# A change to a kernel

A Trainium2 kernel in raw Bass. Each change is traced through the code before it is run; then its result is given, and at the end why.

## The inputs

From the reference program:

~~~python
kernel_name = 'mk_conv_seq_d2_conv_nchw512_r2_399a17'
~~~

The reference program's inputs, by name, type and shape:

~~~text
x: float32 [16, 256, 32, 32]
L0_conv_theta_w: float32 [32, 256]
L0_conv_phi_w: float32 [32, 256]
L0_conv_g_w: float32 [128, 256]
L0_conv_o_w: float32 [256, 128]
L0_conv_gamma: float32 []
L1_conv_inhibition_filter: float32 [27]
~~~

## The kernel

This version passes the check below. Parts that the changes do not touch are left out, as marked.

~~~python
from contextlib import ExitStack
import concourse.bass as bass
from concourse import mybir
ALU = mybir.AluOpType
ACT = mybir.ActivationFunctionType
AXIS = mybir.AxisListType
F32 = mybir.dt.float32
F32R = mybir.dt.float32r
P = 128
def attention_then_channel_filter(nc, x, proj_wT, o_w, gamma, ring, out):
    B, C, HW = x.shape
    CG = o_w.shape[1]
    K = (proj_wT.shape[1] - CG) // 2
    SIDE = 32
    M = HW // 4
    CT = C // P
    MT = M // P
    HALF = HW // 2
    NT = HALF // P
    MH = M // 2
    R_SHIFT = 3 * K
    SHIFT_ROWS = 2 * 2 * NT
    K_AUG = R_SHIFT + SHIFT_ROWS
    SQUARE = 32
    REACH = 13
    K_EDGE = 3 * 2 * REACH
    EDGE_LOADS = 3 * 2 * 16
    assert HW == SIDE * SIDE and C == 2 * P and CG == P and K == 32 and HALF == 512
    PAIRS = B // 2
    x_v = x.rearrange("b (t p) n -> b p t n", p=P)
    out_v = out.rearrange("b (t p) n -> b p t n", p=P)
    with ExitStack() as ctx:
        def sb(name, shape, dt=F32):
            return ctx.enter_context(nc.sbuf_tensor(name, shape, dt))
        def sem(name):
            return ctx.enter_context(nc.semaphore(name))
# ... lines 37 to 61 left out
        phi_aug = sb("phi_aug", [P, 2, M], F32R)
        thetaphi = sb("thetaphi", [2 * K, 2, HALF])
        thetaphi_rest = sb("thetaphi_rest", [2 * K, 2, HALF])
        phi_pool = sb("phi_pool", [K, M])
# ... lines 66 to 77 left out
        psX = ctx.enter_context(nc.psum_tensor("psX", [P, 2, HALF], F32))
        psZ = ctx.enter_context(nc.psum_tensor("psZ", [P, 2, HALF], F32))
        psY = ctx.enter_context(nc.psum_tensor("psY", [P, 2, HALF], F32))
        psV = ctx.enter_context(nc.psum_tensor("psV", [P, 2, HALF], F32))
# ... lines 82 to 119 left out
        x0_hi_ready = [[sem(f"x0_hi_ready{h}{t}") for t in range(CT)] for h in range(2)]
        x0_lo_ready = [[sem(f"x0_lo_ready{h}{t}") for t in range(CT)] for h in range(2)]
        phi0_pooled = sem("phi0_pooled")
        phi0_hi_ready = [sem("phi0_hi_ready0"), sem("phi0_hi_ready1")]
        phi0_copied = [sem("phi0_copied0"), sem("phi0_copied1")]
        phi0_lo_ready = sem("phi0_lo_ready")
        scores0_done = sem("scores0_done")
        neg_max0_ready = sem("neg_max0_ready")
        shift_parts_zeroed = sem("shift_parts_zeroed")
        ln_sum0_ready = sem("ln_sum0_ready")
        shift0_ready = sem("shift0_ready")
        shift0_hi_ready = sem("shift0_hi_ready")
        shift0_parts_ready = sem("shift0_parts_ready")
        shift0_rows_done = sem("shift0_rows_done")
        x_loaded = [[sem(f"x_loaded{h}{par}") for par in range(2)] for h in range(2)]
        x_hi_ready = [sem("x_hi_ready0"), sem("x_hi_ready1")]
        x_lo_ready = [sem("x_lo_ready0"), sem("x_lo_ready1")]
        x_edge_loaded = [sem("x_edge_loaded0"), sem("x_edge_loaded1")]
        thetaphi_done = sem("thetaphi_done")
        thetaphi_rest_ready = sem("thetaphi_rest_ready")
        thetaphi_summed = sem("thetaphi_summed")
        theta_hi_ready = sem("theta_hi_ready")
        theta_copied = sem("theta_copied")
        theta_lo_ready = sem("theta_lo_ready")
        phi_pooled = sem("phi_pooled")
        phi_hi_ready = sem("phi_hi_ready")
        phi_ready = sem("phi_ready")
        g_done = sem("g_done")
        g_pooled = sem("g_pooled")
        gT_done = sem("gT_done")
        gT_hi_ready = sem("gT_hi_ready")
        gT_lo_ready = sem("gT_lo_ready")
        o_in_done = sem("o_in_done")
        o_in_hi_ready = [sem("o_in_hi_ready0"), sem("o_in_hi_ready1")]
        o_in_lo_ready = [sem("o_in_lo_ready0"), sem("o_in_lo_ready1")]
        scores_done = sem("scores_done")
        neg_max_ready = sem("neg_max_ready")
        exp_sum_ready = sem("exp_sum_ready")
        ln_sum_ready = sem("ln_sum_ready")
        shift_ready = sem("shift_ready")
        shift_hi_ready = sem("shift_hi_ready")
        shift_parts_ready = sem("shift_parts_ready")
        shift_rows_done = sem("shift_rows_done")
        shift_turned = sem("shift_turned")
        shift_rows_ready = sem("shift_rows_ready")
        scoresT_done = sem("scoresT_done")
# ... lines 166 to 172 left out
        def backwards(t, f):
            return band_rev[:, t, (1 - f) * P:(2 - f) * P][:, ::-1]
        def diagonal(tile):
            return bass.AP(tensor=tile, offset=0, ap=[[CT * C, P], [C + P, CT], [1, P]])
        block = ctx.enter_context(nc.Block())
        def upto(per_image, i, par, within):
            return i * (2 * per_image) + (par * per_image + within)
        def from_second(per_image, i, par, within):
            return upto(per_image, i, par, within) - per_image
        def following(i, par):
            return (i, 1) if par == 0 else (i + 1, 0)
        def preceding(i, par):
            return (i - 1, 1) if par == 0 else (i, 0)
        def over_images(engine, image):
            image(0, 0)
            image(0, 1)
            with engine.Fori(1, PAIRS - 1) as i:
                image(i, 0)
                image(i, 1)
            image(PAIRS - 1, 0)
            image(PAIRS - 1, 1)
        def is_number(i):
            return isinstance(i, int)
        def has_next(i, par):
            return not (is_number(i) and i == PAIRS - 1 and par == 1)
        def has_next_but_one(i, par):
            return not (is_number(i) and i == PAIRS - 1)
        def is_last(i, par):
            return not has_next(i, par)
        def is_first(i, par):
            return is_number(i) and i == 0 and par == 0
        def is_second(i, par):
            return is_number(i) and i == 0 and par == 1
        def thetaphi_bank(i, par, h):
            if is_first(i, par):
                return turn_ps[0] if h == 0 else tp_g_o_in_ps
            if is_second(i, par):
                return tp_g_o_in_ps if h == 0 else tp_g_o_in_ps
            return tp_g_o_in_ps
        def g_bank(i, par, h):
            if is_first(i, par):
                return turn_ps[0] if h == 0 else turn_ps[1]
            if is_second(i, par):
                return turn_ps[0] if h == 0 else turn_ps[0]
            return g_out_ps if h == 0 else tp_g_o_in_ps
        def gT_bank(i, par):
            if is_first(i, par):
                return g_out_ps[:, 0:M]
            return turn_ps[par][:, 0:M]
        def o_in_bank(i, par, h):
            if is_last(i, par):
                return scores_ps[h][:, 0, :]
            if h == 0:
                return g_out_ps if is_first(i, par) else turn_ps[1 - par]
            return tp_g_o_in_ps
        def out_bank(i, par, h, f):
            if h == 0:
                if f == 0:
                    return turn_ps[par]
                return turn_ps[1] if is_first(i, par) else g_out_ps
            if f == 1:
                return turn_ps[1 - par]
            return tp_g_o_in_ps if is_last(i, par) else g_out_ps
        @block.sync
        def _(sp):
            def load_half(i, par, h):
                cols = slice(h * HALF, (h + 1) * HALF)
                sp.dma_start(x_raw[:, par, :, cols], x_v[2 * i + par][:, :, cols]).then_inc(x_loaded[h][par], 16)
            def load(i, par):
                for h in range(2):
                    load_half(i, par, h)
# ... lines 244 to 257 left out
            def stack_edges(dst, loaded, parts, first=0):
                for n, part in enumerate(parts, first):
                    for e, rows in enumerate((slice(0, REACH), slice(P - REACH, P))):
                        row = (2 * n + e) * REACH
                        sp.dma_start(dst[row:row + REACH].bitcast(F32), part[rows].bitcast(F32)).then_inc(loaded, 16)
            def x_edges(i, par):
                for h in range(2):
                    sp.wait_ge(x_lo_ready[h], from_second(1, i, par, 1))
                stack_edges(x_edge[:, par], x_edge_loaded[par], (x_hi[:, par], x_hi[:, par], x_lo[:, par]))
            def image0():
# ... lines 268 to 271 left out
                for h in range(2):
                    for t in range(CT):
                        sp.wait_ge(x0_lo_ready[h][t], 1)
                stack_edges(x_edge[:, 0], x_edge_loaded[0], (x_lo[:, 0],), 2)
                sp.wait_ge(x0_lo_ready[0][0], 1)
                sp.wait_ge(x0_lo_ready[0][1], 1)
                sp.wait_ge(thetaphi_done, 1)
                load_half(1, 0, 0)
                sp.wait_ge(x0_lo_ready[1][0], 1)
                sp.wait_ge(x0_lo_ready[1][1], 1)
                sp.wait_ge(thetaphi_done, 2)
                load_half(1, 0, 1)
                x_edges(0, 1)
            def store(i, par):
                for h in range(2):
                    for f in range(CT):
                        sp.wait_ge(out_evacuated[h][f], upto(1, i, par, 1))
                sp.dma_start(out_v[2 * i + par], y[:, par]).then_inc(y_stored[par], 16)
            def image(i, par):
# ... lines 291 to 293 left out
                if has_next_but_one(i, par):
                    for h in range(2):
                        sp.wait_ge(x_lo_ready[h], from_second(1, i, par, 1))
                    load(i + 1, par)
                store(*preceding(i, par))
                if has_next(i, par):
                    x_edges(*following(i, par))
                else:
                    for h, f in ((0, 0), (0, 1), (1, 0)):
                        cols = slice(h * HALF, (h + 1) * HALF)
                        sp.wait_ge(out_evacuated[h][f], upto(1, i, par, 1))
                        sp.dma_start(out_v[2 * i + par][:, f, cols], y[:, par, f, cols]).then_inc(y_stored[par], 16)
            over_images(sp, image)
            sp.wait_ge(y_stored[0], 16 * PAIRS)
            sp.wait_ge(y_stored[1], 16 * (PAIRS - 1 + 4))
        @block.gpsimd
        def _(pool):
            nc.gpsimd.memset(ident[:], 0.0).then_inc(ident_zeroed, 1)
            pool.wait_ge(ident_zeroed, 1)
            nc.gpsimd.affine_select(out=ident[:], in_=ident[:], compare_op=ALU.not_equal, fill=1.0, base=0,
                                    pattern=[[-1, P]], channel_multiplier=1).then_inc(ident_ready, 1)
            def own_tiles():
                first = own_tile[0:SHIFT_ROWS]
                nc.gpsimd.memset(first, 1.0).then_inc(own_tile_ready, 1)
                pool.wait_ge(own_tile_ready, 1)
                nc.gpsimd.affine_select(out=first, in_=first, compare_op=ALU.is_ge, fill=0.0, base=0,
                                        pattern=[[-2, 2 * NT]], channel_multiplier=1).then_inc(own_tile_ready, 1)
                pool.wait_ge(own_tile_ready, 2)
                nc.gpsimd.affine_select(out=first, in_=first, compare_op=ALU.is_ge, fill=0.0, base=1,
                                        pattern=[[2, 2 * NT]], channel_multiplier=-1).then_inc(own_tile_ready, 1)
                pool.wait_ge(own_tile_ready, 3)
            def x0_low(h, t):
                cols = slice(h * HALF, (h + 1) * HALF)
                pool.wait_ge(x0_hi_ready[h][t], 1)
                nc.gpsimd.tensor_tensor(x_lo[:, 0, t, cols], x_raw[:, 0, t, cols],
                                        x_hi[:, 0, t, cols].bitcast(F32), ALU.subtract).then_inc(x0_lo_ready[h][t], 1)
            def band_diagonal():
                pool.wait_ge(band_loaded, CT * 16)
                pool.wait_ge(ident_ready, 1)
                for f in range(CT):
                    last = nc.gpsimd.tensor_tensor(band[:, f, f * P:(f + 1) * P], backwards(f, f), ident[:], ALU.add)
                last.then_inc(band_diagonal_ready, 1)
            def band_rest():
                pool.wait_ge(band_loaded, CT * 16)
                for f in range(CT):
                    last = nc.gpsimd.tensor_copy(band[:, f, (1 - f) * P:(2 - f) * P], backwards(f, 1 - f))
                last.then_inc(band_rest_ready, 1)
            def band_high():
                pool.wait_ge(band_diagonal_ready, 1)
                nc.gpsimd.tensor_copy(diagonal(band_hi), diagonal(band)).then_inc(band_hi_ready, 1)
            def band_low():
                pool.wait_ge(band_hi_ready, 1)
                nc.gpsimd.tensor_tensor(diagonal(band_lo), diagonal(band), diagonal(band_hi).bitcast(F32),
                                        ALU.subtract).then_inc(band_lo_ready, 1)
            def edge_weights():
                pool.wait_ge(edge_w_loaded, EDGE_LOADS)
                rows = 2 * REACH
                edge = edge_w[:, :].rearrange("q (t c) -> q t c", c=P)
                nc.gpsimd.tensor_copy(edge, edge_raw[:, :, ::-1]).then_inc(edge_w_hi_ready, 1)
                pool.wait_ge(edge_w_hi_ready, 1)
                nc.gpsimd.tensor_tensor(edge[0:rows], edge_raw[0:rows, :, ::-1], edge[0:rows].bitcast(F32),
                                        ALU.subtract).then_inc(edge_w_ready, 1)
            def x_low(i, par, h):
                cols = slice(h * HALF, (h + 1) * HALF)
                pool.wait_ge(x_hi_ready[h], from_second(1, i, par, 1))
                nc.gpsimd.tensor_tensor(x_lo[:, par, :, cols], x_raw[:, par, :, cols],
                                        x_hi[:, par, :, cols].bitcast(F32), ALU.subtract).then_inc(x_lo_ready[h], 1)
            def prob_low(i, par, h):
                pool.wait_ge(prob_hi_ready, upto(2, i, par, h + 1))
                pool.wait_ge(prob_ready, upto(2, i, par, h + 1))
                nc.gpsimd.tensor_tensor(prob_lo[:, h], prob[:, h], prob_hi[:, h].bitcast(F32),
                                        ALU.subtract).then_inc(prob_lo_ready, 1)
            own_tiles()
            x0_low(1, 1)
            pool.wait_ge(phi0_lo_ready, 2)
            pool.wait_ge(phi0_copied[0], 1)
            pool.wait_ge(phi0_copied[1], 1)
            x_low(0, 1, 0)
            band_diagonal()
            band_high()
            band_rest()
            x_low(0, 1, 1)
            band_low()
            edge_weights()
            prob_low(0, 0, 0)
            prob_low(0, 0, 1)
            x_low(1, 0, 0)
            x_low(1, 0, 1)
            def image(i, par):
                if is_first(i, par):
                    return
                if has_next(i, par):
                    for h in range(2):
                        pool.wait_ge(theta_lo_ready, upto(2, *following(i, par), h + 1))
                        prob_low(i, par, h)
                if has_next_but_one(i, par):
                    for h in range(2):
                        x_low(i + 1, par, h)
            over_images(pool, image)
        @block.scalar
        def _(act):
            w_v = proj_wT.rearrange("(t p) k -> p t k", p=P)
            act.dma_start(proj_raw[:, :, 0:2 * K], w_v[:, :, 0:2 * K]).then_inc(tp_w_loaded, 16)
            act.dma_start(proj_raw[:, :, 2 * K:2 * K + CG], w_v[:, :, 2 * K:2 * K + CG]).then_inc(g_w_loaded, 16)
            nc.scalar.preload_act_table_set("natural_log_exp_and_others")
            def x_high(i, par, h):
                cols = slice(h * HALF, (h + 1) * HALF)
                act.wait_ge(x_loaded[h][par], 16 * (i + par))
                if not is_second(i, par):
                    act.wait_ge(x_used[h], upto(2, i, par, -2))
                nc.scalar.copy(x_hi[:, par, :, cols], x_raw[:, par, :, cols]).then_inc(x_hi_ready[h], 1)
            def take_thetaphi_rest(i, par, h):
                act.wait_ge(thetaphi_done, upto(2, i, par, h + 1))
                nc.scalar.copy(thetaphi_rest[:, h, :], thetaphi_bank(i, par, h)[2 * K:4 * K, :]).then_inc(thetaphi_rest_ready, 1)
            def theta_high(i, par, h):
                act.wait_ge(thetaphi_summed, from_second(2, i, par, h + 1))
                nc.scalar.copy(theta_aug[0:K, par, h * HALF:(h + 1) * HALF], thetaphi[0:K, h, :]).then_inc(theta_hi_ready, 1)
            def theta_copy(i, par, h):
                if is_second(i, par):
                    act.wait_ge(thetaphi_summed, from_second(2, i, par, h + 1))
                nc.scalar.copy(theta_aug[K:2 * K, par, h * HALF:(h + 1) * HALF], thetaphi[0:K, h, :]).then_inc(theta_copied, 1)
            def exp_sums(i, par, h):
                act.wait_ge(neg_max_ready, from_second(2, i, par, h + 1))
                tiles = scores_ps[h][:, :, :].rearrange("p a (b m) -> p (a b) m", m=M)
                for t in range(NT):
                    col = h * NT + t
                    last = nc.scalar.activation(tiles[:, t, :], tiles[:, t, :], ACT.Exp,
                                                bias=neg_max[:, col:col + 1], accum_out=exp_sum[:, col:col + 1])
                last.then_inc(exp_sum_ready, 1)
            def ln_sums(i, par):
                act.wait_ge(exp_sum_ready, upto(2, i, par, 2))
                nc.scalar.activation(ln_sum_ps, exp_sum[:], ACT.Ln).then_inc(ln_sum_ready, 1)
            def probabilities(i, par, h):
                if is_first(i, par):
                    act.wait_ge(scoresT_done, h + 1)
                nc.scalar.activation(prob[:, h], scores_ps[h][:, :, :], ACT.Exp).then_inc(prob_ready, 1)
            def probabilities_high(i, par, h):
                act.wait_ge(scoresT_done, upto(2, i, par, h + 1))
                nc.scalar.activation(prob_hi[:, h], scores_ps[h][:, :, :], ACT.Exp).then_inc(prob_hi_ready, 1)
            def gT_high(i, par):
                act.wait_ge(gT_done, upto(1, i, par, 1))
                nc.scalar.copy(gT_hi[:], gT_bank(i, par).rearrange("p (t c) -> p t c", t=MT)).then_inc(gT_hi_ready, 1)
            def o_in_high(i, par, h):
                act.wait_ge(o_in_done, upto(2, i, par, h + 1))
                nc.scalar.copy(o_in_hi[:, h], o_in_bank(i, par, h)).then_inc(o_in_hi_ready[h], 1)
            def out_of_psum(i, par, h, f):
                act.wait_ge(out_done[h][f], upto(1, i, par, 1))
                if not (is_number(i) and i == 0):
                    act.wait_ge(y_stored[par], 16 * i)
                nc.scalar.copy(y[:, par, f, h * HALF:(h + 1) * HALF], out_bank(i, par, h, f)).then_inc(out_evacuated[h][f], 1)
            def x0_high(h, t):
                cols = slice(h * HALF, (h + 1) * HALF)
                act.wait_ge(x0_loaded[h][t], 16)
                nc.scalar.copy(x_hi[:, 0, t, cols], x_raw[:, 0, t, cols]).then_inc(x0_hi_ready[h][t], 1)
            def g_weights_high():
                act.wait_ge(g_w_loaded, 16)
                nc.scalar.copy(g_hi_w[:], g_raw).then_inc(g_w_hi_ready, 1)
            def tp_weights_high():
                act.wait_ge(tp_w_loaded, 16)
                nc.scalar.copy(tp_w[:, :, 0:2], tp_raw).then_inc(proj_w_hi_ready, 1)
            def phi0_copy(h):
                cols = slice(h * MH, (h + 1) * MH)
                act.wait_ge(phi0_pooled, h + 1)
                nc.scalar.copy(phi_aug[2 * K:3 * K, 0, cols], phi_pool[:, cols]).then_inc(phi0_copied[h], 1)
            def theta0_high(h):
                act.wait_ge(thetaphi_done, h + 1)
                nc.scalar.copy(theta_aug[0:K, 0, h * HALF:(h + 1) * HALF], thetaphi_bank(0, 0, h)[0:K, :]).then_inc(theta_hi_ready, 1)
            def theta0_copy(h):
                cols = slice(h * HALF, (h + 1) * HALF)
                act.wait_ge(theta_hi_ready, h + 1)
                nc.scalar.copy(theta_aug[K:2 * K, 0, cols], theta_aug[0:K, 0, cols].bitcast(F32)).then_inc(theta_copied, 1)
            def exp_sums0(pair):
                act.wait_ge(neg_max0_ready, min(pair + 1, 3))
                tiles = scores_ps[pair // 2][:, pair % 2, :].rearrange("p (b m) -> p b m", m=M)
                for t in range(2):
                    col = 2 * pair + t
                    last = nc.scalar.activation(tiles[:, t, :], tiles[:, t, :], ACT.Exp,
                                                bias=neg_max[:, col:col + 1], accum_out=exp_sum[:, col:col + 1])
                if pair % 2 == 1:
                    last.then_inc(exp_sum_ready, 1)
            def ln_sums0(h):
                act.wait_ge(exp_sum_ready, h + 1)
                nc.scalar.activation(first_ln_sum_ps[h], exp_sum[:, h * NT:(h + 1) * NT], ACT.Ln).then_inc(ln_sum0_ready, 1)
            tp_weights_high()
# ... lines 478 to 484 left out
            theta0_high(1)
            phi0_copy(1)
            theta0_copy(1)
            x_high(0, 1, 1)
            exp_sums0(0)
            exp_sums0(1)
            ln_sums0(0)
            take_thetaphi_rest(0, 1, 0)
            exp_sums0(2)
            exp_sums0(3)
            ln_sums0(1)
            gT_high(0, 0)
            probabilities_high(0, 0, 0)
            probabilities(0, 0, 0)
            take_thetaphi_rest(0, 1, 1)
            theta_copy(0, 1, 0)
            theta_high(0, 1, 0)
            probabilities_high(0, 0, 1)
            theta_high(0, 1, 1)
            o_in_high(0, 0, 0)
            probabilities(0, 0, 1)
            theta_copy(0, 1, 1)
            x_high(1, 0, 0)
            exp_sums(0, 1, 0)
            exp_sums(0, 1, 1)
            ln_sums(0, 1)
            x_high(1, 0, 1)
            out_of_psum(0, 0, 1, 1)
            take_thetaphi_rest(1, 0, 0)
            def image(i, par):
                ni, npar = following(i, par)
                if is_first(i, par):
                    return
                gT_high(i, par)
                probabilities_high(i, par, 0)
                if has_next(i, par):
                    theta_high(ni, npar, 0)
                probabilities(i, par, 0)
                if has_next(i, par):
# ... lines 524 to 527 left out
                probabilities(i, par, 1)
                if not has_next(i, par):
                    for h in range(2):
                        o_in_high(i, par, h)
                    for h in range(2):
                        out_of_psum(i, par, h, 1)
                    act.wait_ge(out_evacuated[1][1], upto(1, i, par, 1))
                    act.dma_start(out_v[2 * i + par][:, 1, HALF:HW], y[:, par, 1, HALF:HW]).then_inc(y_stored[par], 16)
                    return
                for h in range(2):
# ... lines 538 to 552 left out
        def _(dve):
            nc.vector.memset(idle_operand[:].bitcast(F32), 0.0).then_inc(idle_operand_ready, 1)
            nc.vector.memset(phi_aug[R_SHIFT:P, :, :].bitcast(F32), 1.0).then_inc(phi_ones_ready, 1)
            nc.vector.memset(shift_parts[:].bitcast(F32), 0.0).then_inc(shift_parts_zeroed, 1)
            def round_ident():
                dve.wait_ge(ident_ready, 1)
                nc.vector.tensor_copy(ident_r[:], ident[:]).then_inc(ident_r_ready, 1)
            def tp_weights_low():
                dve.wait_ge(proj_w_hi_ready, 1)
                nc.vector.tensor_tensor(tp_w[:, :, 2:4], tp_raw, tp_w[:, :, 0:2].bitcast(F32),
                                        ALU.subtract).then_inc(proj_w_ready, 1)
            def pool2(dst, src):
                return nc.vector.tensor_reduce(dst.rearrange("p (r c) -> p r c", c=SIDE // 2),
                                               src.rearrange("p (r a c b) -> p r c a b", a=2, b=2, c=SIDE // 2),
                                               AXIS.XY, ALU.max)
            def sum_thetaphi(i, par, h):
                dve.wait_ge(thetaphi_rest_ready, from_second(2, i, par, h + 1))
                nc.vector.tensor_tensor(thetaphi[:, h, :], thetaphi_bank(i, par, h)[0:2 * K, :], thetaphi_rest[:, h, :],
                                        ALU.add).then_inc(thetaphi_summed, 1)
            def theta_low(i, par, h):
                cols = slice(h * HALF, (h + 1) * HALF)
                dve.wait_ge(theta_hi_ready, upto(2, i, par, h + 1))
                nc.vector.tensor_tensor(theta_aug[2 * K:3 * K, par, cols], thetaphi[0:K, h, :],
                                        theta_aug[0:K, par, cols].bitcast(F32), ALU.subtract).then_inc(theta_lo_ready, 1)
            def pool_phi(i, par, h):
                dve.wait_ge(thetaphi_summed, from_second(2, i, par, h + 1))
                if is_second(i, par) and h == 0:
                    for half in range(2):
                        dve.wait_ge(phi0_hi_ready[half], 1)
                        dve.wait_ge(phi0_copied[half], 1)
                pool2(phi_pool[:, h * MH:(h + 1) * MH], thetaphi[K:2 * K, h, :]).then_inc(phi_pooled, 1)
            def split_phi(i, par):
                dve.wait_ge(phi_pooled, from_second(2, i, par, 2))
                for rows in (slice(0, K), slice(2 * K, 3 * K)):
                    nc.vector.tensor_copy(phi_aug[rows, par, :], phi_pool[:]).then_inc(phi_hi_ready, 1)
                dve.wait_ge(phi_hi_ready, from_second(2, i, par, 2))
                nc.vector.tensor_tensor(phi_aug[K:2 * K, par, :], phi_pool[:], phi_aug[0:K, par, :].bitcast(F32),
                                        ALU.subtract).then_inc(phi_ready, 1)
            def pool_g(i, par, h):
                if is_second(i, par) and h == 0:
                    dve.wait_ge(gT_done, 1)
                dve.wait_ge(g_done, upto(2, i, par, h + 1))
                pool2(g_pool[:, h * MH:(h + 1) * MH], g_bank(i, par, h)).then_inc(g_pooled, 1)
            def gT_low(i, par):
                dve.wait_ge(gT_hi_ready, upto(1, i, par, 1))
                nc.vector.tensor_tensor(gT_lo[:], gT_bank(i, par).rearrange("p (t c) -> p t c", t=MT),
                                        gT_hi[:].bitcast(F32), ALU.subtract).then_inc(gT_lo_ready, 1)
            def o_in_high(i, par, h):
                dve.wait_ge(o_in_done, upto(2, i, par, h + 1))
                nc.vector.tensor_copy(o_in_hi[:, h], o_in_bank(i, par, h)).then_inc(o_in_hi_ready[h], 1)
            def o_in_low(i, par, h):
                dve.wait_ge(o_in_hi_ready[h], upto(1, i, par, 1))
                nc.vector.tensor_tensor(o_in_lo[:, h], o_in_bank(i, par, h), o_in_hi[:, h].bitcast(F32),
                                        ALU.subtract).then_inc(o_in_lo_ready[h], 1)
            def out_of_psum(i, par, h, f):
                dve.wait_ge(out_done[h][f], upto(1, i, par, 1))
                if not (is_number(i) and i == 0):
                    dve.wait_ge(y_stored[par], 16 * i)
                nc.vector.tensor_copy(y[:, par, f, h * HALF:(h + 1) * HALF], out_bank(i, par, h, f)).then_inc(out_evacuated[h][f], 1)
            def prob_low(i, par, h):
                dve.wait_ge(prob_hi_ready, upto(2, i, par, h + 1))
                dve.wait_ge(prob_ready, upto(2, i, par, h + 1))
                nc.vector.tensor_tensor(prob_lo[:, h], prob[:, h], prob_hi[:, h].bitcast(F32),
                                        ALU.subtract).then_inc(prob_lo_ready, 1)
            def maxima(i, par, h):
                dve.wait_ge(scores_done, from_second(2, i, par, h + 1))
                tiles = scores_ps[h][:, :, :].rearrange("p a (b m) -> p (a b) m", m=M)
                nc.vector.tensor_reduce(neg_max[:, h * NT:(h + 1) * NT], tiles, AXIS.X, ALU.max,
                                        negate=True).then_inc(neg_max_ready, 1)
            def shifts(i, par):
                dve.wait_ge(ln_sum_ready, from_second(1, i, par, 1))
                nc.vector.tensor_tensor(shift_sum_ps, neg_max[:], ln_sum_ps, ALU.subtract).then_inc(shift_ready, 1)
                dve.wait_ge(shift_ready, from_second(1, i, par, 1))
                nc.vector.tensor_copy(shift_parts[:, 0:2 * NT, 0], shift_sum_ps).then_inc(shift_hi_ready, 1)
                dve.wait_ge(shift_hi_ready, from_second(1, i, par, 1))
                nc.vector.tensor_tensor(shift_parts[:, 0:2 * NT, 1], shift_sum_ps, shift_parts[:, 0:2 * NT, 0].bitcast(F32),
                                        ALU.subtract).then_inc(shift_parts_ready, 1)
            def own_rows(tiles):
                return own_tile[0:SHIFT_ROWS, tiles].rearrange("r (t o) -> r t o", o=1).broadcast_to([SHIFT_ROWS, NT, P])
            def shift_rows(i, par, h):
                dve.wait_ge(shift_rows_done, from_second(1, i, par, 1))
                row = shift_ps[:, :].rearrange("q (o n) -> q o n", o=1).broadcast_to([SHIFT_ROWS, NT, P])
                rows = theta_aug[R_SHIFT:K_AUG, par, :].rearrange("q (t n) -> q t n", n=P)
                tiles = slice(h * NT, (h + 1) * NT)
                nc.vector.tensor_tensor(rows[:, tiles, :], row, own_rows(tiles), ALU.mult).then_inc(shift_rows_ready, 1)
            def turned(i, par):
                return from_second(1, i, par, 0)
            def turn_shifts(i, par):
                parts = shift_parts[:, :, :].rearrange("p t s -> p (t s)").bitcast(F32)
                dve.wait_ge(shift_parts_ready, from_second(1, i, par, 1))
                for q in range(0, P, SQUARE):
                    last = nc.vector.transpose(shift_turned_ps[0:SQUARE, q:q + SQUARE], parts[q:q + SQUARE, :])
                last.then_inc(shift_turned, 1)
            def spread_shifts(i, par, h):
                tiles = slice(h * NT, (h + 1) * NT)
                rows = theta_aug[R_SHIFT:K_AUG, par, :].rearrange("r (t n) -> r t n", n=P)
                dve.wait_ge(shift_turned, turned(i, par))
                row = shift_turned_ps[0:SHIFT_ROWS, :].rearrange("r (o n) -> r o n", o=1).broadcast_to([SHIFT_ROWS, NT, P])
                nc.vector.tensor_tensor(rows[:, tiles, :], row, own_rows(tiles), ALU.mult).then_inc(shift_rows_ready, 1)
            def x0_high(h, t):
                cols = slice(h * HALF, (h + 1) * HALF)
                dve.wait_ge(x0_loaded[h][t], 16)
                nc.vector.tensor_copy(x_hi[:, 0, t, cols], x_raw[:, 0, t, cols]).then_inc(x0_hi_ready[h][t], 1)
            def x0_low(h, t):
                cols = slice(h * HALF, (h + 1) * HALF)
                dve.wait_ge(x0_hi_ready[h][t], 1)
                nc.vector.tensor_tensor(x_lo[:, 0, t, cols], x_raw[:, 0, t, cols],
                                        x_hi[:, 0, t, cols].bitcast(F32), ALU.subtract).then_inc(x0_lo_ready[h][t], 1)
            def g_weights_low():
                dve.wait_ge(g_w_hi_ready, 1)
                nc.vector.tensor_tensor(g_lo_w[:], g_raw, g_hi_w[:].bitcast(F32), ALU.subtract).then_inc(g_w_ready, 1)
            def phi0_high(h):
                cols = slice(h * MH, (h + 1) * MH)
                dve.wait_ge(phi0_pooled, h + 1)
                nc.vector.tensor_copy(phi_aug[0:K, 0, cols], phi_pool[:, cols]).then_inc(phi0_hi_ready[h], 1)
            def phi0_copy(h):
                cols = slice(h * MH, (h + 1) * MH)
                dve.wait_ge(phi0_pooled, h + 1)
                nc.vector.tensor_copy(phi_aug[2 * K:3 * K, 0, cols], phi_pool[:, cols]).then_inc(phi0_copied[h], 1)
            def pool_phi0(h):
                dve.wait_ge(thetaphi_done, h + 1)
                pool2(phi_pool[:, h * MH:(h + 1) * MH], thetaphi_bank(0, 0, h)[K:2 * K, :]).then_inc(phi0_pooled, 1)
            def theta0_low(h):
                cols = slice(h * HALF, (h + 1) * HALF)
                dve.wait_ge(theta_hi_ready, h + 1)
                nc.vector.tensor_tensor(theta_aug[2 * K:3 * K, 0, cols], thetaphi_bank(0, 0, h)[0:K, :],
                                        theta_aug[0:K, 0, cols].bitcast(F32), ALU.subtract).then_inc(theta_lo_ready, 1)
            def phi0_low(h):
                cols = slice(h * MH, (h + 1) * MH)
                dve.wait_ge(phi0_hi_ready[h], 1)
                nc.vector.tensor_tensor(phi_aug[K:2 * K, 0, cols], phi_pool[:, cols], phi_aug[0:K, 0, cols].bitcast(F32),
                                        ALU.subtract).then_inc(phi0_lo_ready, 1)
            def maxima0(scores, first, end):
                dve.wait_ge(scores0_done, min(end // 2, 3))
                tiles = scores.rearrange("p (b m) -> p b m", m=M) if end - first == 2 else scores[:, :, :].rearrange("p a (b m) -> p (a b) m", m=M)
                nc.vector.tensor_reduce(neg_max[:, first:end], tiles, AXIS.X, ALU.max,
                                        negate=True).then_inc(neg_max0_ready, 1)
            def shifts0(h):
                tiles = slice(h * NT, (h + 1) * NT)
                dve.wait_ge(ln_sum0_ready, h + 1)
                nc.vector.tensor_tensor(first_shift_sum_ps[h], neg_max[:, tiles], first_ln_sum_ps[h],
                                        ALU.subtract).then_inc(shift0_ready, 1)
                dve.wait_ge(shift0_ready, h + 1)
                if h == 0:
                    dve.wait_ge(shift_parts_zeroed, 1)
                else:
                    dve.wait_ge(shift0_rows_done, 1)
                nc.vector.tensor_copy(shift_parts[:, tiles, 0], first_shift_sum_ps[h]).then_inc(shift0_hi_ready, 1)
# ... lines 701 to 703 left out
            def shift_rows0(h):
                if h == 0:
                    dve.wait_ge(own_tile_ready, 3)
                dve.wait_ge(shift0_rows_done, h + 1)
                row = first_shift_ps[h].rearrange("q (o n) -> q o n", o=1).broadcast_to([SHIFT_ROWS, NT, P])
                rows = theta_aug[R_SHIFT:K_AUG, 0, :].rearrange("q (t n) -> q t n", n=P)
                tiles = slice(h * NT, (h + 1) * NT)
                nc.vector.tensor_tensor(rows[:, tiles, :], row, own_rows(tiles),
                                        ALU.mult).then_inc(shift_rows_ready, 1)
            def w2_high():
                dve.wait_ge(w2_done, 1)
                dve.wait_ge(gamma_loaded, 16)
                nc.vector.tensor_scalar(w2_hi[:], w2_ps, gamma_sb[:, 0:1], None, ALU.mult).then_inc(w2_hi_ready, 1)
            def w2_low():
                dve.wait_ge(w2_hi_ready, 1)
                nc.vector.scalar_tensor_tensor(w2_lo[:], w2_ps, gamma_sb[:, 0:1], w2_hi[:].bitcast(F32),
                                               ALU.mult, ALU.subtract).then_inc(w2_ready, 1)
            tp_weights_low()
            x0_high(0, 0)
            round_ident()
            x0_low(0, 0)
            x0_low(0, 1)
            g_weights_low()
            x0_low(1, 0)
            pool_phi0(0)
            theta0_low(0)
            phi0_high(0)
            phi0_copy(0)
            phi0_low(0)
            pool_phi0(1)
            phi0_high(1)
            phi0_low(1)
            theta0_low(1)
            maxima0(psX[:, 0, :], 0, 2)
            pool_g(0, 0, 0)
            maxima0(psX[:, 1, :], 2, 4)
            pool_g(0, 0, 1)
            maxima0(psZ, 4, 8)
            shifts0(0)
            sum_thetaphi(0, 1, 0)
            shift_rows0(0)
            pool_g(0, 1, 0)
            shifts0(1)
            w2_high()
            pool_phi(0, 1, 0)
            shift_rows0(1)
# ... lines 750 to 804 left out
        def _(pe):
            def three(dst, w_parts, v_parts, first, last):
                (wh, wl), (vh, vl) = w_parts, v_parts
                nc.tensor.matmul(dst, wh, vh, start=first, stop=False)
                nc.tensor.matmul(dst, wh, vl, start=False, stop=False)
                return nc.tensor.matmul(dst, wl, vh, start=False, stop=last)
            def x_parts(par, t, h):
                cols = slice(h * HALF, (h + 1) * HALF)
                return x_hi[:, par, t, cols], x_lo[:, par, t, cols]
            def theta_phi(i, par, h):
# ... lines 815 to 818 left out
                else:
                    pe.wait_ge(thetaphi_summed, from_second(2, i, par, 1))
                cols = slice(h * HALF, (h + 1) * HALF)
                for part, ready in ((x_hi, x_hi_ready), (x_lo, x_lo_ready)):
                    for t in range(CT):
                        if t == 0:
                            pe.wait_ge(ready[h], from_second(1, i, par, 1))
                        last = nc.tensor.matmul(thetaphi_bank(i, par, h), tp_w[:, t].rearrange("p a k -> p (a k)"),
                                                part[:, par, t, cols], start=part is x_hi and t == 0,
                                                stop=part is x_lo and t == CT - 1)
                last.then_inc(thetaphi_done, 1)
            def g_projection(i, par, h):
                if is_second(i, par):
                    pe.wait_ge(g_w_ready, 1)
                elif h == 0:
                    pe.wait_ge(out_evacuated[1][0], upto(1, i, par, -1))
                else:
                    pe.wait_ge(thetaphi_summed, from_second(2, i, par, 2))
                pe.wait_ge(x_lo_ready[h], from_second(1, i, par, 1))
                for t in range(CT):
                    last = three(g_bank(i, par, h), (g_hi_w[:, t, :], g_lo_w[:, t, :]), x_parts(par, t, h), t == 0, t == CT - 1)
                last.then_inc(g_done, 1)
            def g_transposed(i, par):
                if is_first(i, par):
                    pe.wait_ge(ident_r_ready, 1)
                elif not is_second(i, par):
                    pe.wait_ge(out_evacuated[1][1], upto(1, i, par, 0))
                pe.wait_ge(g_pooled, upto(2, i, par, 2))
                for t in range(MT):
                    tile = slice(t * P, (t + 1) * P)
                    last = nc.tensor.transpose(gT_bank(i, par)[:, tile], g_pool[:, tile], ident[:])
                last.then_inc(gT_done, 1)
            def scores(i, par, h):
                pe.wait_ge(theta_lo_ready, upto(2, i, par, h + 1))
                pe.wait_ge(theta_copied, upto(2, i, par, h + 1))
                pe.wait_ge(phi_ready, from_second(1, i, par, 1))
                if is_second(i, par):
                    pe.wait_ge(prob_hi_ready, h + 1)
                pe.wait_ge(prob_ready, upto(2, i, par, h - 1))
                tiles = scores_ps[h][:, :, :].rearrange("p a (b m) -> p (a b) m", m=M)
                for t in range(NT):
                    n0 = h * HALF + t * P
                    last = nc.tensor.matmul(tiles[:, t, :], theta_aug[0:R_SHIFT, par, n0:n0 + P],
                                            phi_aug[0:R_SHIFT, par, :], start=True, stop=True)
                last.then_inc(scores_done, 1)
            def shifts_to_rows(i, par):
                pe.wait_ge(shift_parts_ready, from_second(1, i, par, 1))
                nc.tensor.matmul(shift_ps, shift_parts[:, 0:2 * NT, :].rearrange("p t s -> p (t s)"), ident_r[:],
                                 start=True, stop=True).then_inc(shift_rows_done, 1)
            def scores_transposed(i, par, h):
                if is_first(i, par):
                    pe.wait_ge(phi_ones_ready, 1)
                pe.wait_ge(shift_rows_ready, upto(2, i, par, h + 1))
                for t in range(MT):
                    last = nc.tensor.matmul(scores_ps[h][:, t, :], phi_aug[0:K_AUG, par, t * P:(t + 1) * P],
                                            theta_aug[0:K_AUG, par, h * HALF:(h + 1) * HALF], start=True, stop=True)
                last.then_inc(scoresT_done, 1)
            def filter_x(i, par, h, f):
                if is_first(i, par):
                    pe.wait_ge(x0_lo_ready[h][f], 1)
                elif (h, f) == (0, 0):
                    pe.wait_ge(gT_lo_ready, upto(1, i, par, 1))
# ... lines 881 to 902 left out
            def attention_input_high(i, par, h):
# ... lines 904 to 909 left out
                pe.wait_ge(gT_lo_ready, upto(1, i, par, 1))
                pe.wait_ge(prob_ready if is_last(i, par) else prob_hi_ready, upto(2, i, par, h + 1))
                for t in range(MT):
                    for g_part in (gT_hi, gT_lo):
                        nc.tensor.matmul(o_in_bank(i, par, h), g_part[:, t, :], prob_hi[:, h, t, :],
                                         start=t == 0 and g_part is gT_hi, stop=False)
            def attention_input_low(i, par, h):
                pe.wait_ge(prob_lo_ready, upto(2, i, par, h + 1))
                for t in range(MT):
                    last = nc.tensor.matmul(o_in_bank(i, par, h), gT_hi[:, t, :], prob_lo[:, h, t, :],
                                            start=False, stop=t == MT - 1)
                last.then_inc(o_in_done, 1)
            def add_high_attention(i, par, h, f):
                cols = slice(f * P, (f + 1) * P)
                if is_first(i, par) and h == 0:
                    pe.wait_ge(w2_ready, 1)
                pe.wait_ge(o_in_hi_ready[h], upto(1, i, par, 1))
                for w2_part in (w2_hi, w2_lo):
                    nc.tensor.matmul(out_bank(i, par, h, f), w2_part[:, cols], o_in_hi[:, h, :], start=False, stop=False)
            def add_low_attention(i, par, h, f):
                cols = slice(f * P, (f + 1) * P)
                pe.wait_ge(o_in_lo_ready[h], upto(1, i, par, 1))
                nc.tensor.matmul(out_bank(i, par, h, f), w2_hi[:, cols], o_in_lo[:, h, :],
                                 start=False, stop=True).then_inc(out_done[h][f], 1)
            def idle_matmuls(count, bank):
                for _ in range(count):
                    nc.tensor.matmul(bank, idle_operand[:, 0:P], idle_operand[:, :], start=True, stop=True)
            def theta_phi0(h, t):
                pe.wait_ge(tp_w_loaded, 16)
                pe.wait_ge(x0_loaded[h][t], 16)
                last = nc.tensor.matmul(thetaphi_bank(0, 0, h)[0:2 * K, :], proj_raw[:, t, 0:2 * K], x_raw[:, 0, t, h * HALF:(h + 1) * HALF],
                                        start=t == 0, stop=t == CT - 1)
                if t == CT - 1:
                    last.then_inc(thetaphi_done, 1)
            def g0_high_weights(h):
                pe.wait_ge(g_w_hi_ready, 1)
                for t in range(CT):
                    pe.wait_ge(x0_lo_ready[h][t], 1)
                    high, low = x_parts(0, t, h)
                    nc.tensor.matmul(g_bank(0, 0, h), g_hi_w[:, t, :], high, start=t == 0, stop=False)
                    nc.tensor.matmul(g_bank(0, 0, h), g_hi_w[:, t, :], low, start=False, stop=False)
            def g0_low_weights(h):
                pe.wait_ge(g_w_ready, 1)
                for t in range(CT):
                    last = nc.tensor.matmul(g_bank(0, 0, h), g_lo_w[:, t, :], x_parts(0, t, h)[0], start=False, stop=t == CT - 1)
                last.then_inc(g_done, 1)
            def scores0(first, end):
                h = first // NT
                pe.wait_ge(theta_lo_ready, h + 1)
                pe.wait_ge(theta_copied, h + 1)
                pe.wait_ge(phi0_copied[0], 1)
                pe.wait_ge(phi0_copied[1], 1)
                pe.wait_ge(phi0_lo_ready, 2)
                tiles = scores_ps[h][:, :, :].rearrange("p a (b m) -> p (a b) m", m=M)
                for t in range(first, end):
                    last = nc.tensor.matmul(tiles[:, t % NT, :], theta_aug[0:R_SHIFT, 0, t * P:(t + 1) * P],
                                            phi_aug[0:R_SHIFT, 0, :], start=True, stop=True)
                last.then_inc(scores0_done, 1)
            def fold_weights():
                pe.wait_ge(o_loaded, 16)
                pe.wait_ge(band_diagonal_ready, 1)
                pe.wait_ge(band_rest_ready, 1)
                for t in range(CT):
                    last = nc.tensor.matmul(w2_ps, o_sb[:, t, :], band[:, t, :], start=t == 0, stop=t == CT - 1)
                last.then_inc(w2_done, 1)
            def shifts_to_rows0(h):
                pe.wait_ge(ident_r_ready, 1)
                pe.wait_ge(shift0_parts_ready, h + 1)
                nc.tensor.matmul(first_shift_ps[h], shift_parts[:, 0:2 * NT, :].rearrange("p t s -> p (t s)"), ident_r[:],
                                 start=True, stop=True).then_inc(shift0_rows_done, 1)
# ... lines 980 to 985 left out
            pe.wait_ge(theta_lo_ready, 1)
            pe.wait_ge(phi0_pooled, 1)
            g0_high_weights(0)
            g0_low_weights(0)
# ... lines 990 to 994 left out
            pe.wait_ge(theta_lo_ready, 2)
            pe.wait_ge(phi0_pooled, 2)
            theta_phi(0, 1, 0)
            pe.wait_ge(g_pooled, 1)
# ... lines 999 to 1089 left out
def kernel(x, L0_conv_theta_w, L0_conv_phi_w, L0_conv_g_w, L0_conv_o_w, L0_conv_gamma, L1_conv_inhibition_filter):
# ... lines 1091 to 1094 left out
    B, C, H, W = x.shape
# ... lines 1096 to 1111 left out
    aps = [nc.dram_tensor(name, a.shape, mybir.dt.from_np(a.dtype), kind="ExternalInput").ap()
           for name, a in arrays.items()]
    out = nc.dram_tensor("out", (B, C, H * W), F32, kind="ExternalOutput").ap()
# ... lines 1115 to 1118 left out
~~~

## The check

Each version is built for the chip and then run in the instruction-level simulator with its race detector on. The run must end, and the outputs must be finite and agree with the reference within bounds. A version can fail by a data race, a semaphore race, a deadlock, NaN or inf, wrong values, a read of memory that it has not written, or a refusal by the build. The simulator fills memory that was never written with NaN and refuses most reads of bytes that still belong to an earlier tile.

## Change 1, to the kernel above

~~~diff
--- before.py
+++ after.py
@@ -144,6 +144,7 @@
         phi_pooled = sem("phi_pooled")
         phi_hi_ready = sem("phi_hi_ready")
         phi_ready = sem("phi_ready")
+        phi1_copied = sem("phi1_copied")
         g_done = sem("g_done")
         g_pooled = sem("g_pooled")
         gT_done = sem("gT_done")
@@ -327,6 +328,11 @@
                 pool.wait_ge(x0_hi_ready[h][t], 1)
                 nc.gpsimd.tensor_tensor(x_lo[:, 0, t, cols], x_raw[:, 0, t, cols],
                                         x_hi[:, 0, t, cols].bitcast(F32), ALU.subtract).then_inc(x0_lo_ready[h][t], 1)
+            def phi0_copy(h):
+                cols = slice(h * MH, (h + 1) * MH)
+                pool.wait_ge(phi0_pooled, h + 1)
+                pool.wait_ge(x0_lo_ready[1][1], 1)
+                nc.gpsimd.tensor_copy(phi_aug[2 * K:3 * K, 0, cols], phi_pool[:, cols]).then_inc(phi0_copied[h], 1)
             def band_diagonal():
                 pool.wait_ge(band_loaded, CT * 16)
                 pool.wait_ge(ident_ready, 1)
@@ -365,6 +371,7 @@
                                         ALU.subtract).then_inc(prob_lo_ready, 1)
             own_tiles()
             x0_low(1, 1)
+            phi0_copy(0)
             pool.wait_ge(phi0_lo_ready, 2)
             pool.wait_ge(phi0_copied[0], 1)
             pool.wait_ge(phi0_copied[1], 1)
@@ -451,6 +458,9 @@
             def tp_weights_high():
                 act.wait_ge(tp_w_loaded, 16)
                 nc.scalar.copy(tp_w[:, :, 0:2], tp_raw).then_inc(proj_w_hi_ready, 1)
+            def phi1_copy():
+                act.wait_ge(phi_pooled, 2)
+                nc.scalar.copy(phi_aug[2 * K:3 * K, 1, :], phi_pool[:]).then_inc(phi1_copied, 1)
             def phi0_copy(h):
                 cols = slice(h * MH, (h + 1) * MH)
                 act.wait_ge(phi0_pooled, h + 1)
@@ -502,6 +512,7 @@
             probabilities_high(0, 0, 1)
             theta_high(0, 1, 1)
             o_in_high(0, 0, 0)
+            phi1_copy()
             probabilities(0, 0, 1)
             theta_copy(0, 1, 1)
             x_high(1, 0, 0)
@@ -580,12 +591,18 @@
                     for half in range(2):
                         dve.wait_ge(phi0_hi_ready[half], 1)
                         dve.wait_ge(phi0_copied[half], 1)
+                if not (is_number(i) and i == 0) and h == 0:
+                    dve.wait_ge(phi1_copied, 1)
                 pool2(phi_pool[:, h * MH:(h + 1) * MH], thetaphi[K:2 * K, h, :]).then_inc(phi_pooled, 1)
             def split_phi(i, par):
                 dve.wait_ge(phi_pooled, from_second(2, i, par, 2))
-                for rows in (slice(0, K), slice(2 * K, 3 * K)):
-                    nc.vector.tensor_copy(phi_aug[rows, par, :], phi_pool[:]).then_inc(phi_hi_ready, 1)
-                dve.wait_ge(phi_hi_ready, from_second(2, i, par, 2))
+                if is_second(i, par):
+                    nc.vector.tensor_copy(phi_aug[0:K, par, :], phi_pool[:]).then_inc(phi_hi_ready, 1)
+                    dve.wait_ge(phi_hi_ready, 1)
+                else:
+                    for rows in (slice(0, K), slice(2 * K, 3 * K)):
+                        nc.vector.tensor_copy(phi_aug[rows, par, :], phi_pool[:]).then_inc(phi_hi_ready, 1)
+                    dve.wait_ge(phi_hi_ready, from_second(2, i, par, 1))
                 nc.vector.tensor_tensor(phi_aug[K:2 * K, par, :], phi_pool[:], phi_aug[0:K, par, :].bitcast(F32),
                                         ALU.subtract).then_inc(phi_ready, 1)
             def pool_g(i, par, h):
@@ -665,10 +682,6 @@
                 cols = slice(h * MH, (h + 1) * MH)
                 dve.wait_ge(phi0_pooled, h + 1)
                 nc.vector.tensor_copy(phi_aug[0:K, 0, cols], phi_pool[:, cols]).then_inc(phi0_hi_ready[h], 1)
-            def phi0_copy(h):
-                cols = slice(h * MH, (h + 1) * MH)
-                dve.wait_ge(phi0_pooled, h + 1)
-                nc.vector.tensor_copy(phi_aug[2 * K:3 * K, 0, cols], phi_pool[:, cols]).then_inc(phi0_copied[h], 1)
             def pool_phi0(h):
                 dve.wait_ge(thetaphi_done, h + 1)
                 pool2(phi_pool[:, h * MH:(h + 1) * MH], thetaphi_bank(0, 0, h)[K:2 * K, :]).then_inc(phi0_pooled, 1)
@@ -728,7 +741,6 @@
             pool_phi0(0)
             theta0_low(0)
             phi0_high(0)
-            phi0_copy(0)
             phi0_low(0)
             pool_phi0(1)
             phi0_high(1)
@@ -853,6 +865,7 @@
                 pe.wait_ge(theta_copied, upto(2, i, par, h + 1))
                 pe.wait_ge(phi_ready, from_second(1, i, par, 1))
                 if is_second(i, par):
+                    pe.wait_ge(phi1_copied, 1)
                     pe.wait_ge(prob_hi_ready, h + 1)
                 pe.wait_ge(prob_ready, upto(2, i, par, h - 1))
                 tiles = scores_ps[h][:, :, :].rearrange("p a (b m) -> p (a b) m", m=M)
~~~

### Trace

1. Hunks in order.
   - New semaphore `phi1_copied`.
   - Pool gains `phi0_copy(h)`: reads `phi_pool[:, cols]`, writes `phi_aug[64:96, 0, cols]`, increments `phi0_copied[h]`.
   - Pool calls `phi0_copy(0)` after `x0_low(1, 1)`.
   - ACT gains `phi1_copy`: waits `phi_pooled` 2, copies `phi_pool` to `phi_aug[64:96, 1, :]`, increments `phi1_copied`.
   - ACT calls it between `o_in_high(0, 0, 0)` and `probabilities(0, 0, 1)`.
   - DVE `pool_phi` gains a wait on `phi1_copied` for i other than literal 0, h == 0.
   - DVE `split_phi` makes one copy for the second image and two otherwise, with a shifted `phi_hi_ready` target.
   - DVE `phi0_copy` and its one printed call are removed.
   - PE `scores` waits `phi1_copied` for the second image.

2. Pool `phi0_copy(0)`. K = 32, M = 256, MH = 128: it reads `phi_pool[0:32, 0:128]` and writes `phi_aug[64:96, 0, 0:128]`. Who writes the source? DVE `pool_phi0(0)`, with `.then_inc(phi0_pooled, 1)`; the copy has `pool.wait_ge(phi0_pooled, h + 1)` with target 1. `pool_phi0(1)` supplies value 2 but writes columns 128:256, so it can overlap the Pool read without sharing a byte. The wait on `x0_lo_ready[1][1]` is met by the Pool instruction just before it, so it cannot block for ever once that instruction runs.

3. Is the operand legal for Pool? Both sides are SBUF, so the PSUM ban stated on the Trainium skill's GPSIMD page does not touch it. Starts 0 and 64 are 32-aligned. Input is F32 and output F32R, an elementwise copy. That page says each core owns 16 partitions for ordinary compute; it does not say whether a copy may shift by whole quadrants. Its warning about consecutive Pool instructions concerns data written by the previous Pool instruction; here the source is from DVE behind a semaphore. A small doubt about the partition shift remains, with no printed line against it.

4. Consumers of `phi0_copied[0]`. PE `scores0` has `pe.wait_ge(phi0_copied[0], 1)`, so the tensor engine reads rows 64:96 after the Pool write. DVE `pool_phi(0, 1, 0)` waits both `phi0_copied` entries before overwriting `phi_pool`, closing the write-after-read against Pool. DVE's later `split_phi(1, 0)` write of `phi_aug[64:96, 0, :]` comes behind that same DVE wait.

5. Could Pool block someone? Its new wait needs `pool_phi0(0)`, which needs `thetaphi_done` 1 from `theta_phi0` on raw inputs. DVE's printed predecessors (`tp_weights_low`, `x0_high`, `round_ident`, the `x0_low` calls, `g_weights_low`) need ident, which Pool makes at its very start, ACT's weight and `x0_high` copies, and SP's loads of `x_raw`. None needs a Pool instruction after `phi0_copy(0)`. The following Pool waits already asked for `phi0_copied[0]` and `phi0_lo_ready` 2, and DVE reaches `phi0_low(1)` with nothing from Pool but ident.

6. Removed DVE call. `phi0_high(0)` is now followed by `phi0_low(0)`, which keeps `dve.wait_ge(phi0_hi_ready[h], 1)`. The removed `phi0_pooled` wait is still made by `phi0_high(0)` with the same target. ACT's printed `phi0_copy(1)` keeps the h = 1 half.

7. `split_phi` counts. Second image: `phi_pooled` target is `from_second(2, 0, 1, 2)` = 4 − 2 = 2; one increment of `phi_hi_ready`, wait 1. Image (1, 0): two more, total 3; target `from_second(2, 1, 0, 1)` = 4 + 1 − 2 = 3. Image (1, 1): total 5; target 4 + 2 + 1 − 2 = 5. Image (i, par) in general: 4i + 2par − 1, agreeing with the sum in the Fori and at the last image. Every increment and wait is on DVE, so no unordered increment can satisfy one early. Printed lines show no other waiter on `phi_hi_ready`.

8. `phi1_copy` data. `phi_pooled` reaches 2 only after `pool_phi(0, 1, 0)` and `(0, 1, 1)`, the latter's increment attached to the instruction. May a third increment arrive before ACT reads? `pool_phi(1, 0, 0)` has i = 1, a number other than 0, and h == 0, so it waits `phi1_copied` 1; its h = 1 sibling follows on DVE. Symbolic i gives `is_number` false, hence the wait is also emitted in the loop, where the semaphore stays at 1. `pool_phi(0, 1, *)` has i = 0 and does not wait, which avoids waiting on its own consumer. The write-after-read on `phi_pool` is closed.

9. `phi_aug[64:96, 1, :]`. The initial memset covers only rows 96:128 (`R_SHIFT` = 96). ACT is the first writer of 64:96 for par 1. PE `scores(0, 1, h)` waits `phi1_copied` and `phi_ready` for both halves; `scores_transposed(0, 1, h)` follows through `shift_rows_ready`, downstream of those scores. DVE overwrites these rows in `split_phi(1, 1)`, after `pool_phi(1, 0, 0)` waited on ACT. Both write-after-write and first read are ordered.

10. Deadlock around the ACT position. ACT order: `take_thetaphi_rest(0, 1, 1)`, `theta_copy(0, 1, 0)`, `theta_high` twice with `probabilities_high(0, 0, 1)`, `o_in_high(0, 0, 0)`, `phi1_copy`. `phi1_copy` needs DVE `pool_phi(0, 1, 1)`, which needs `thetaphi_summed` 2, fed by the earlier take. That same value is demanded by `theta_high(0, 1, 1)`, before `phi1_copy`, so the sum exists. DVE's place for `pool_phi(0, 1, 1)` is in lines left out.

11. Does PE `scores(0, 1, 0)` close a cycle? It now needs `phi1_copied`, behind ACT's wait for `o_in_done` 1, which comes from PE `attention_input_low(0, 0, 0)`. If PE issued `scores(0, 1, 0)` before that call, the two would lock. Previously h = 0 needed only ACT work placed before `o_in_high(0, 0, 0)`, so old waits do not decide it. For h = 1, `prob_ready` target is `upto(2, 0, 1, 0)` = 2, met by `probabilities(0, 0, 1)` after `o_in_high(0, 0, 0)`; so the passing code must already issue the attention of (0, 0, 0) before `scores(0, 1, 1)`. The PE order for h = 0 is in lines left out, so nothing printed completes the cycle.

12. Weighing. Counts, buffer reuse and first reads close. The riskiest new access is ACT's read of `phi_pool` against `pool_phi(1, 0, 0)`, closed by `dve.wait_ge(phi1_copied, 1)`. What stays open is a possible hang through the unseen PE order of `scores(0, 1, 0)` against `attention_input_low(0, 0, 0)`, then the Pool partition shift. No printed line shows a failure, so the forecast is a pass, with a deadlock as the main alternative.

Verdict before the run: it passes the check (chance of passing: 77 in 100).

### Result

The version passed the check. It also gave the right result on a Trainium2 chip.

## Why change 1 passed

A near version failed with a data race:

~~~text
RaceCondition: Serialization hazard (Pool instruction with Q7 core 4 writing SBUF partitions 64-79 then Pool instruction with Q7 core 0 writing SBUF partitions 64-79): the earlier instruction is Pool instruction #11 and engine Pool is only synchronized with Pool instructions through #10 when the current instruction issues; two Q7 cores both reading, or both writing, the same 16 SBUF partitions at the same time can corrupt data and hang the Pool engine (seen on trn2 hardware). Make the Pool engine wait for the earlier instruction's completion before it issues the current one.
Earlier instruction:
[cut]
~~~

From that version to this one:

~~~diff
--- before.py
+++ after.py
@@ -332,4 +332,5 @@
                 cols = slice(h * MH, (h + 1) * MH)
                 pool.wait_ge(phi0_pooled, h + 1)
+                pool.wait_ge(x0_lo_ready[1][1], 1)
                 nc.gpsimd.tensor_copy(phi_aug[2 * K:3 * K, 0, cols], phi_pool[:, cols]).then_inc(phi0_copied[h], 1)
             def band_diagonal():
~~~

The place most easily broken is Pool's `phi0_copy(0)` directly after `x0_low(1, 1)`. The earlier instruction writes `x_lo[:, 0, t, cols]` over all 128 partitions, so Q7 core 4 writes partitions 64-79. The copy writes `phi_aug[2 * K:3 * K, 0, cols]`, that is 64:96; cores are counted from the operand's start partition, so core 0 writes 64-79. Different tensors do not help: the message forbids two cores both writing the same 16 partitions at one time, even without shared bytes.

`pool.wait_ge(x0_lo_ready[1][1], 1)` keeps it right. Its printed source is the increment on that very `x0_low(1, 1)`, so the copy issues after its completion. The near version lacked only this line. Its message names core 4, then core 0, both writing 64-79; Pool instruction #11 is likely `x0_low(1, 1)` and the later one `phi0_copy(0)`. The wait on `phi0_pooled` orders DVE's data, not the preceding Pool instruction.

On the other side, `x_low(0, 1, 0)` again has core 4 writing 64-79; `pool.wait_ge(phi0_copied[0], 1)` already stood before it.

The rule comes from the message. The GPSIMD page supports it: consecutive Pool instructions are no barrier between cores, though its stated case is a stale read. Elsewhere, `phi1_copied` orders ACT's copy before both its PE reader and DVE's reuse of `phi_pool`.

The trace in hindsight. The pass was forecast without its deciding reason. Step 2 treated the wait on `x0_lo_ready[1][1]` only as unable to block; step 3 considered only data dependence and missed core 4 and core 0 both writing 64-79. False in step 12: "The riskiest new access is ACT's read of `phi_pool`"; it is Pool's write of `phi_aug[64:96, 0, 0:128]`, as the near run shows. The semaphore counts in step 7 recompute correctly: 1, 3, 5. Steps 10 and 11 left order questions to omitted lines; the pass settles that no such hang occurs. It also settles step 3's partition-shift doubt for this copy, in the simulator and, by the separate chip run, on trn2.

To carry over. When an instruction on a 32-partition slice moves to Pool, map Q7 cores from each operand's start partition and check that a completion wait separates it from the Pool instructions before and after it wherever different cores touch the same 16 partitions.
